# A change to a kernel

A Trainium2 kernel in raw Bass. Each change is traced through the code before it is run; then its result is given, and at the end why.

## The inputs

From the reference program:

~~~python
kernel_name = 'mk_audio_tower_d2_tok_audfeat1024_r4_b1efff'
~~~

The reference program's inputs, by name, type and shape:

~~~text
x: float32 [64, 1, 750]
L0_tok_w1: float32 [32, 1, 15]
L0_tok_b1: float32 [32]
L0_tok_w2: float32 [64, 32, 7]
L0_tok_b2: float32 [64]
L0_tok_w3: float32 [256, 64, 9]
L0_tok_b3: float32 [256]
L0_tok_w4: float32 [256, 8, 3]
L0_tok_b4: float32 [256]
L0_tok_w5: float32 [256, 256, 1]
L0_tok_b5: float32 [256]
L0_tok_rope_freqs: float32 [8]
L0_tok_norm_w: float32 [256]
L0_attn_w_qkv: float32 [768, 256]
L0_attn_b_qkv: float32 [768]
L0_attn_w_o: float32 [256, 256]
L0_attn_b_o: float32 [256]
L0_ffn_w1: float32 [1024, 256]
L0_ffn_conv_w: float32 [1024, 1, 3]
L0_ffn_conv_b: float32 [1024]
L0_ffn_w2: float32 [256, 1024]
L1_attn_Wq: float32 [256, 256]
L1_attn_bq: float32 [256]
L1_attn_Wk: float32 [256, 256]
L1_attn_bk: float32 [256]
L1_attn_Wv: float32 [256, 256]
L1_attn_bv: float32 [256]
L1_attn_Wo: float32 [256, 256]
L1_attn_bo: float32 [256]
L1_ffn_ln1_g: float32 [256]
L1_ffn_ln1_b: float32 [256]
L1_ffn_ln2_g: float32 [256]
L1_ffn_ln2_b: float32 [256]
L1_ffn_wq: float32 [256, 256]
L1_ffn_bq: float32 [256]
L1_ffn_wk: float32 [256, 256]
L1_ffn_bk: float32 [256]
L1_ffn_wv: float32 [256, 256]
L1_ffn_bv: float32 [256]
L1_ffn_wo: float32 [256, 256]
L1_ffn_bo: float32 [256]
L1_ffn_gate_w: float32 [256, 8]
L1_ffn_gate_b: float32 [8]
L1_ffn_w1: float32 [8, 256, 1024]
L1_ffn_b1: float32 [8, 1024]
L1_ffn_w2: float32 [8, 1024, 256]
L1_ffn_b2: float32 [8, 256]
~~~

## The kernel

This version passes the check below. Parts that the changes do not touch are left out, as marked.

~~~python
from contextlib import ExitStack
import numpy as np
import concourse.bass as bass
from concourse import mybir
F32 = mybir.dt.float32
BF16 = mybir.dt.bfloat16
ALU = mybir.AluOpType
ACT = mybir.ActivationFunctionType
AX = mybir.AxisListType
P = 128
B, L = 64, 750
T = 5
D = 256
KC = D // P
NT = 4
BT = B // NT
R = BT * T
N = B * T
C1, K1, S1 = 32, 15, 8
C2, K2, S2 = 64, 7, 4
K3, S3 = 9, 5
TM = P // C1
# ... lines 23 to 46 stand in the diff
        out[name] = (at, n)
        at += n
    return out, at
COL, NCOL = places(COLS)
ROW, NROW = places(ROWS)
CON, NCON = places(CONST)
def tower(nc, a, out):
    with ExitStack() as ctx:
        def sb(name, shape, dt=F32):
            return ctx.enter_context(nc.sbuf_tensor(name, shape, dt))
        sems = {}
        def S(name):
            if name not in sems:
                sems[name] = ctx.enter_context(nc.semaphore(name))
            return sems[name]
        ps = ctx.enter_context(nc.psum_tensor("ps", [P, 8, 512], F32))
        xw = sb("xw", [P, NG, B])
        w1 = sb("w1", [P, NJ, P])
        w2 = sb("w2", [P, 2, P])
# ... lines 66 to 79 stand in the diff
        eb2 = sb("eb2", [E, D])
        cols = sb("cols", [P, NCOL])
        rows = sb("rows", [R, NROW])
        con = sb("con", [P, NCON])
# ... lines 84 to 90 stand in the diff
        def row(name):
            at, n = ROW[name]
            return rows[:, at:at + n]
        def cst(name, p=slice(None)):
            at, n = CON[name]
            return con[p, at:at + n]
        ident = cst("ident")
        ARENA = max(78 * B, 2 * FG * N)
        arena = sb("arena", [P, ARENA])
        H1 = arena[:, 0:25 * B].rearrange("p (u b) -> p u b", b=B)
# ... lines 101 to 109 stand in the diff
        Y = sb("Y", [R, NT, D])
        Z = sb("Z", [R, NT, D])
# ... lines 112 to 122 stand in the diff
        bc = sb("bc", [P, N])
        diag = sb("diag", [R, NT, R])
        st = sb("st", [R, NT, 6])
        mv = sb("mv", [R, NT, 2])
        ve = sb("ve", [R, NT])
        sd = sb("sd", [R, NT])
        rs = sb("rs", [R, NT])
        rt = sb("rt", [R, NT])
# ... lines 131 to 139 stand in the diff
        wsum = sb("wsum", [P, 2])
        wsc = sb("wsc", [P, 2])
        wiv = sb("wiv", [P, 2])
        cwq = sb("cwq", [P, 24])
        lg = sb("lg", [R, NT, E])
        lm = sb("lm", [R, NT])
        oh = sb("oh", [R, NT, E])
        ohT = sb("ohT", [E, N])
        dmask = fq[0:R, 0:E * N].rearrange("p (e i n) -> p e i n", e=E, i=NT)
        mask = arena[:, 0:E * N].rearrange("p (e n) -> p e n", e=E)
# ... lines 150 to 156 stand in the diff
        def _(sp):
            def load(dst, name, sem):
                sp.dma_start(dst, a[name]).then_inc(S(sem), 16)
            load(xw[:], "xw", "ld_x")
            load(w1[:], "w1", "ld_x")
            load(cols[:], "cols", "ld_cols")
            load(con[:], "con", "ld_con")
            load(w2[:], "w2", "ld_w2")
            load(w3[:], "w3", "ld_w3")
            load(w4[:], "w4", "ld_w4")
# ... lines 167 to 177 stand in the diff
                if e >= RING:
                    sp.wait_ge(S("mid_used"), (e - RING + 1) * FG)
                sp.dma_start(ring1[:, e % RING], a["e1"][e]).then_inc(S(f"ld_e{e % RING}"), 16)
                sp.dma_start(ring2[:, e % RING], a["e2"][e]).then_inc(S(f"ld_e{e % RING}"), 16)
            o = out.rearrange("(i b) t d -> (b t) i d", i=NT)
            for i in range(NT):
                sp.wait_ge(S("out_ready"), i + 1)
                sp.dma_start(o[:, i, :], Y[:, i, :]).then_inc(S("stored"), 16)
            sp.wait_ge(S("stored"), 16 * NT)
        @block.gpsimd
        def _(pool):
            n = [0]
            def step(ins):
                n[0] += 1
                ins.then_inc(S("pool_steps"), 1)
            def settle():
                pool.wait_ge(S("pool_steps"), n[0])
            for dst, done in ((H1[:, 0, :], None), (H1[64:128, 24, :], "h1_zeros"), (H2[0:64, 0:4, :], None),
                              (H2[0:64, 28, :], None), (H2[64:128, 0:3, :], None),
                              (H2[64:128, 27:29, :], None), (H3[:, :, 0, :], None), (H3[:, :, 6, :], "h3_zeros")):
                step(nc.gpsimd.memset(dst, 0.0))
# ... lines 199 to 207 stand in the diff
                pool.wait_ge(S("w_scale"), w + 1)
                step(nc.gpsimd.tensor_scalar(src[:], src[:], wsc[:, w:w + 1], ROUND, ALU.mult, ALU.add))
                settle()
                step(nc.gpsimd.tensor_scalar(src[:], src[:], ROUND, 1.0, ALU.subtract, ALU.min))
# ... lines 212 to 214 left out
        def _(act):
            def copy_out(dst, src):
                return nc.scalar.activation(dst, src, ACT.Identity)
            act.wait_ge(S("angles"), 1)
            nc.scalar.activation(cs[:], ang[:], ACT.Sin).then_inc(S("sincos"), 1)
            act.wait_ge(S("ld_cols"), 16)
            act.wait_ge(S("h1_zeros"), 1)
            for j in range(NJ):
                act.wait_ge(S("conv1"), j + 1)
                src = ps[:, j, :].rearrange("p (g b) -> p g b", b=B)
                if j < NJ - 1:
                    nc.scalar.activation(H1[:, 1 + j:23 + j:3, :], src, ACT.Gelu,
                                         bias=col("b1")).then_inc(S("h1"), 1)
                else:
                    nc.scalar.activation(H1[:, 3:22:3, :], src[:, 0:7, :], ACT.Gelu, bias=col("b1"))
                    nc.scalar.activation(H1[0:64, 24, :], src[0:64, 7, :], ACT.Gelu,
                                         bias=col("b1", 0, slice(0, 64))).then_inc(S("h1"), 1)
            act.wait_ge(S("h3_zeros"), 1)
            for q in range(3):
                act.wait_ge(S("conv2"), q + 1)
                src = ps[:, 3 + q, :].rearrange("p (u b) -> p u b", b=B)
                nc.scalar.activation(H2[0:64, 4 + 8 * q:12 + 8 * q, :], src[0:64], ACT.Gelu,
                                     bias=col("b2", 0, slice(0, 64)))
                nc.scalar.activation(H2[64:128, 3 + 8 * q:11 + 8 * q, :], src[64:128], ACT.Gelu,
                                     bias=col("b2", 0, slice(64, 128))).then_inc(S("h2"), 1)
            for m in range(KC):
                act.wait_ge(S("conv3"), m + 1)
                nc.scalar.activation(H3[:, m, 1:6, :], ps[:, 6 + m, 0:N].rearrange("p (t b) -> p t b", b=B),
                                     ACT.Gelu, bias=col("b3", m)).then_inc(S("h3"), 1)
            for m in range(KC):
                act.wait_ge(S("conv4"), m + 1)
                nc.scalar.activation(H4[:, m, :].rearrange("p (b t) -> p t b", t=T),
                                     ps[:, m, 0:N].rearrange("p (t b) -> p t b", b=B),
                                     ACT.Gelu, bias=col("b4", m)).then_inc(S("h4"), 1)
# ... lines 249 to 252 left out
            act.wait_ge(S("ld_f1"), 16)
            nc.scalar.activation(f1q[:], f1[:], ACT.Abs, accum_out=wsum[:, 0:1])
            act.wait_ge(S("ld_f2"), 16)
# ... lines 256 to 262 stand in the diff
                nc.scalar.activation(sd[:], ve[:], ACT.Sqrt).then_inc(S(tag + "_root"), 1)
            def half_T(tag, affine=None):
                act.wait_ge(S(tag + "_turned"), 1)
                if affine:
                    nc.scalar.activation(ZT[:, 0, :], ps[:, 0, 0:N], ACT.Identity, bias=col(affine[1], 0),
                                         scale=col(affine[0], 0)).then_inc(S(tag + "_T"), 1)
                else:
                    copy_out(ZT[:, 0, :], ps[:, 0, 0:N]).then_inc(S(tag + "_T"), 1)
# ... lines 271 to 282 stand in the diff
            for g in range(FG):
                act.wait_ge(S("hid_scaled"), g + 1)
                nc.scalar.activation(hidc[:, g, :], hid[:, g, :], ACT.Identity, bias=col("cb", g),
                                     scale=cwq[:, 3 * g + 1:3 * g + 2]).then_inc(S("tap1"), 1)
# ... lines 287 to 323 stand in the diff
            copy_out(ohT[:], ps[0:E, 3, 0:N]).then_inc(S("oh_T"), 1)
            for e in range(0, E, 2):
                act.wait_ge(S("mask_bc"), e + 1)
                copy_out(mask[:, e, :], ps[:, 4 + e % 4, 0:N]).then_inc(S("mask_a"), 1)
            for u in range(E * FG):
# ... lines 329 to 331 left out
                nc.scalar.activation(mid[:, u % MID, :], ps[:, u % 4, 0:N], ACT.Relu,
                                     bias=col("eb1", u)).then_inc(S("mid_relu"), 1)
            act.wait_ge(S("moe"), 1)
            copy_out(yT[:, 0, :], ps[:, 6, 0:N]).then_inc(S("moe_T"), 1)
        @block.vector
        def _(dve):
            n = [0]
            def step(ins):
                n[0] += 1
                ins.then_inc(S("dve_steps"), 1)
            def settle():
                dve.wait_ge(S("dve_steps"), n[0])
# ... lines 344 to 351 stand in the diff
            settle()
            step(V_.tensor_scalar(trn[:, 0, :], ang[:, 0, :], 1.0 / (2 * PI), 0.25, ALU.mult, ALU.add))
            step(V_.tensor_scalar(trn[:, 1, :], ang[:, 1, :], 1.0 / (2 * PI), None, ALU.mult))
            settle()
            step(V_.tensor_scalar(trn[:], trn[:], ROUND, None, ALU.add))
            settle()
            step(V_.tensor_scalar(trn[:], trn[:], ROUND, None, ALU.subtract))
            settle()
            for c in TURN:
                step(V_.scalar_tensor_tensor(out=ang[:], in0=trn[:], scalar=-c, in1=ang[:],
                                             op0=ALU.mult, op1=ALU.add))
                settle()
# ... lines 364 to 373 stand in the diff
                V_.tensor_tensor(Y[:, 2 * h:2 * h + 2, :], ps[0:R, 2 + h, :].rearrange("p (i d) -> p i d", i=2),
                                 b5, ALU.add).then_inc(S("conv5_biased"), 1)
            dve.wait_ge(S("sincos"), 1)
            dve.wait_ge(S("h5"), 2)
            yv = Y[:].rearrange("p i (h k c) -> p (i h) k c", h=HB, c=2)
# ... lines 379 to 386 stand in the diff
            step(V_.tensor_tensor(zv[:, :, :, 1], yv[:, :, :, 0], sinb, ALU.mult))
            settle()
            step(V_.tensor_tensor(zv[:, :, :, 0], zv[:, :, :, 0], t0, ALU.subtract))
            V_.tensor_tensor(zv[:, :, :, 1], zv[:, :, :, 1], t1, ALU.add).then_inc(S("roped"), 1)
            def inverse_root(tag):
                dve.wait_ge(S(tag + "_root"), 1)
                step(V_.reciprocal(rs[:], sd[:]))
                settle()
                step(V_.tensor_tensor(rt[:], rs[:], rs[:], ALU.mult))
                settle()
                step(V_.tensor_tensor(rt[:], rt[:], ve[:], ALU.mult))
                settle()
                step(V_.tensor_scalar(rt[:], rt[:], -0.5, 1.5, ALU.mult, ALU.add))
# ... lines 400 to 407 left out
            V_.tensor_scalar(cwq[:], cols[:, COL["cw"][0]:COL["cw"][0] + 24], wiv[:, 0:1], None,
                             ALU.mult).then_inc(S("w_scale"), 2)
            dve.wait_ge(S("squares"), 1)
            V_.tensor_scalar(ve[:], ve[:], 1.0 / D, 1e-8, ALU.mult, ALU.add).then_inc(S("rms_var"), 1)
# ... lines 412 to 416 left out
            def layernorm(tag, bias=None, dst=Z):
# ... lines 418 to 423 left out
                V_.tensor_scalar(ve[:], mv[:, :, 1], 1e-5, None, ALU.add).then_inc(S(tag + "_var"), 1)
                dve.wait_ge(S(tag + "_var"), 1)
                inverse_root(tag)
                for i in range(NT):
                    V_.tensor_scalar(dst[:, i, :], X[:, i, :], mv[:, i, 0:1], rs[:, i:i + 1],
                                     ALU.subtract, ALU.mult).then_inc(S(tag + "_z"), 1)
                if bias:
                    dve.wait_ge(S(tag + "_z"), NT)
                    step(V_.tensor_tensor(X[:], X[:], row(bias).unsqueeze(1).to_broadcast([R, NT, D]), ALU.add))
                    settle()
            def half_T(tag, affine=None):
                dve.wait_ge(S(tag + "_turned"), 2)
                if affine:
                    V_.tensor_scalar(ZT[:, 1, :], ps[:, 1, 0:N], col(affine[0], 1), col(affine[1], 1),
# ... lines 438 to 470 stand in the diff
                step(V_.reciprocal(qs[:], amax[:]))
                step(V_.tensor_scalar(iv[:], amax[:], 1.0 / 127.0, None, ALU.mult))
                settle()
                step(V_.tensor_scalar(qs[:], qs[:], 127.0, None, ALU.mult))
                settle()
            def diagonal(sc, tag):
                V_.tensor_tensor(diag[:], ident[0:R, 0:R].unsqueeze(1).to_broadcast([R, NT, R]),
                                 sc[:].unsqueeze(2).to_broadcast([R, NT, R]), ALU.mult).then_inc(S(tag), 1)
            layernorm("ln1")
            dve.wait_ge(S("ln1_z"), NT)
            step(V_.tensor_reduce(amax[:], Z[:], AX.X, ALU.max, apply_absolute_value=True))
# ... lines 482 to 488 left out
            V_.tensor_scalar(Zq[:], Z[:], -128.0, None, ALU.max).then_inc(S("zq"), 1)
# ... lines 490 to 495 left out
            for g in range(FG):
                dve.wait_ge(S("ff1"), g + 1)
                V_.tensor_tensor(hid[:, g, :], ps[:, FFB[g], 0:N], bc[:], ALU.mult).then_inc(S("hid_scaled"), 1)
            dve.wait_ge(S("hid_scaled"), FG)
            for g in range(FG):
# ... lines 501 to 507 left out
                V_.scalar_tensor_tensor(out=dst[:, :, 0:T - 1], in0=src[:, :, 1:T],
                                        scalar=cwq[:, 3 * g + 2:3 * g + 3], in1=dst[:, :, 0:T - 1],
                                        op0=ALU.mult, op1=ALU.add).then_inc(S("conv_done"), 1)
# ... lines 511 to 522 left out
            for g in range(FG):
                step(V_.tensor_tensor(hid[:, g, :], hid[:, g, :], bc[:], ALU.mult))
            settle()
            step(V_.tensor_scalar(hid[:], hid[:], ROUND, None, ALU.add))
            settle()
            step(V_.tensor_scalar(hid[:], hid[:], ROUND, 127.0, ALU.subtract, ALU.min))
            settle()
            V_.tensor_scalar(hq[:], hid[:], -128.0, None, ALU.max).then_inc(S("hq"), 1)
            for i in range(NT):
                dve.wait_ge(S("ff2"), i // 2 + 1)
                step(V_.scalar_tensor_tensor(out=X[:, i, :], in0=ps[0:R, 2 + i // 2, (i % 2) * D:(i % 2 + 1) * D],
# ... lines 534 to 596 stand in the diff
            dve.wait_ge(S("logits"), 1)
            step(V_.tensor_tensor(lg[:], ps[0:R, 2, 0:NT * E].rearrange("p (i e) -> p i e", i=NT),
                                  row("gb").unsqueeze(1).to_broadcast([R, NT, E]), ALU.add))
            settle()
            step(V_.tensor_reduce(lm[:], lg[:], AX.X, ALU.max))
            settle()
            step(V_.tensor_tensor(lg[:], lg[:], lm[:].unsqueeze(2).to_broadcast([R, NT, E]), ALU.is_equal))
            settle()
            step(V_.tensor_tensor(lg[:], lg[:], cst("rank", slice(0, R)).unsqueeze(1).to_broadcast([R, NT, E]),
                                  ALU.mult))
            settle()
            step(V_.tensor_reduce(lm[:], lg[:], AX.X, ALU.max))
            settle()
            V_.tensor_tensor(oh[:], lg[:], lm[:].unsqueeze(2).to_broadcast([R, NT, E]),
                             ALU.is_equal).then_inc(S("onehot"), 1)
            dve.wait_ge(S("onehot"), 1)
            for e in range(E):
                V_.tensor_tensor(dmask[:, e], identb[0:R, 0:R].unsqueeze(1).to_broadcast([R, NT, R]),
                                 oh[:, :, e].unsqueeze(2).to_broadcast([R, NT, R]),
                                 ALU.mult).then_inc(S("mask_diag"), 1)
# ... lines 617 to 619 left out
            dve.wait_ge(S("mask_a"), E // 2)
            dve.wait_ge(S("mask_v"), E // 2)
            for u in range(E * FG):
                dve.wait_ge(S("mid_relu"), u + 1)
                V_.tensor_tensor(mid[:, u % MID, :], mid[:, u % MID, :], mask[:, u // FG, :],
                                 ALU.mult).then_inc(S("mid"), 1)
            dve.wait_ge(S("moe"), 2)
            V_.tensor_copy(yT[:, 1, :], ps[:, 7, 0:N]).then_inc(S("moe_T"), 1)
            for h in range(2):
                dve.wait_ge(S("moe_turned"), h + 1)
                V_.tensor_tensor(Y[:, 2 * h:2 * h + 2, :], ps[0:R, h, :].rearrange("p (i d) -> p i d", i=2),
                                 Y[:, 2 * h:2 * h + 2, :], ALU.add).then_inc(S("out_ready"), 2)
        @block.tensor
        def _(pe):
            mm = nc.tensor.matmul
            pe.wait_ge(S("ld_x"), 32)
            for j in range(NJ):
                mm(ps[:, j, :], w1[:, j, :], xw[:], start=True, stop=True).then_inc(S("conv1"), 1)
            pe.wait_ge(S("ld_w2"), 16)
            pe.wait_ge(S("h1"), NJ)
# ... lines 640 to 646 left out
            pe.wait_ge(S("h2"), 3)
# ... lines 648 to 660 left out
            def token_major(bank, lhs, rhs, sem, nk=KC):
                for i in range(NT):
                    for k in range(nk):
                        ins = mm(ps[0:R, bank + i // 2, (i % 2) * D:(i % 2 + 1) * D],
                                 lhs(k, i), rhs(k), start=(k == 0), stop=(k == nk - 1))
                    if i % 2:
                        ins.then_inc(S(sem), 1)
            def tile(x):
                return lambda k, i: x[:, k, i * R:(i + 1) * R]
            token_major(2, tile(H4), lambda k: w5[:, k, :], "conv5")
            pe.wait_ge(S("ones"), 1)
            pe.wait_ge(S("w_sums"), 1)
            mm(ps[:, 4, 0:2], ones[:], wsum[:], start=True, stop=True).then_inc(S("w_total"), 1)
            def turn(src, tag, wait):
                pe.wait_ge(S("ld_con"), 16)
                for k in range(KC):
                    for i in range(NT):
                        if k == 0:
                            pe.wait_ge(S(wait), i + 1)
# ... lines 680 to 723 stand in the diff
                    ins = nc.tensor.transpose(ps[:, k, :].bitcast(BF16)[:, i * R:(i + 1) * R],
                                              Zq[:, i, k * P:(k + 1) * P], identb[0:R, 0:R])
                ins.then_inc(S("zq_turned"), 1)
            pe.wait_ge(S("iv1_diag"), 1)
            mm(ps[:, 2, 0:N], ones[0:R, :], diag[:], start=True, stop=True).then_inc(S("iv1_bc"), 1)
            pe.wait_ge(S("zq_T"), 2)
            pe.wait_ge(S("w_ternary"), 2)
            for g in range(FG):
                if g >= 5:
                    pe.wait_ge(S("hid_scaled"), g - 4)
                for k in range(KC):
                    ins = mm(ps[:, FFB[g], 0:N], f1q[:, k * FF + g * P:k * FF + (g + 1) * P], ZqT[:, k, :],
# ... lines 736 to 738 left out
            for i in range(NT):
                ins = nc.tensor.transpose(ps[0:R, 0, i * P:(i + 1) * P], mx1[:, i * R:(i + 1) * R], ident)
            ins.then_inc(S("mx1_turned"), 1)
            pe.wait_ge(S("qs2_diag"), 1)
# ... lines 743 to 803 stand in the diff
            for i in range(NT):
                for k in range(KC):
                    ins = mm(ps[0:R, 2, i * E:(i + 1) * E], ZT[:, k, i * R:(i + 1) * R], gw[:, k, :],
# ... lines 807 to 809 left out
            for i in range(NT):
                ins = nc.tensor.transpose(ps[0:E, 3, i * R:(i + 1) * R], oh[:, i, :], ident[0:R, 0:R])
            ins.then_inc(S("oh_turned"), 1)
            for e in range(E):
# ... lines 814 to 816 left out
                mm(ps[:, 4 + e % 4, 0:N], onesb[0:R, :], dmask[:, e], start=True, stop=True).then_inc(S("mask_bc"), 1)
            pe.wait_ge(S("oh_T"), 1)
            pe.wait_ge(S("mask_a"), E // 2)
            pe.wait_ge(S("mask_v"), E // 2)
# ... lines 821 to 823 left out
            for u in range(E * FG + LAG):
                if u < E * FG:
                    e, g = u // FG, u % FG
                    if g == 0:
                        pe.wait_ge(S(f"ld_e{e % RING}"), 32 * (e // RING + 1))
# ... lines 829 to 852 left out
def _turned(w):
    o, i = w.shape
    return np.ascontiguousarray(w.T.reshape(i // P, P, o).transpose(1, 0, 2))
def _halves(v):
    return v.reshape(-1, P).T
def _layout(x):
# ... lines 859 to 870 left out
    for t in range(TM):
        for s in range(2):
            k = t + 4 * s - 1
            if k >= 0:
                w[t, :, s, :, :] = f["L0_tok_w2"][:, :, k].T[:, None, :]
    a["w2"] = w.reshape(P, 2, P)
    w = np.zeros((2, C2, 5, D), np.float32)
    for k in range(K3):
        w[k % 2, :, k // 2, :] = f["L0_tok_w3"][:, :, k].T
    a["w3"] = w.reshape(P, 5, D)
    w = np.zeros((P, KC, 3, P), np.float32)
    for g in range(D // 8):
        m, c = g // 16, (g % 16) * 8
# ... lines 884 to 898 stand in the diff
    a["eb2"] = f["L1_ffn_b2"]
# ... lines 900 to 926 stand in the diff
    return {k: np.ascontiguousarray(v) for k, v in a.items()}
def kernel(**inputs):
# ... lines 929 to 936 left out
    out = nc.dram_tensor("out", (B, T, D), F32, kind="ExternalOutput").ap()
# ... lines 938 to 940 left out
~~~

## The check

Each version is built for the chip and then run in the instruction-level simulator with its race detector on. The run must end, and the outputs must be finite and agree with the reference within bounds. A version can fail by a data race, a semaphore race, a deadlock, NaN or inf, wrong values, a read of memory that it has not written, or a refusal by the build. The simulator fills memory that was never written with NaN and refuses most reads of bytes that still belong to an earlier tile. The race detector takes semaphore waits and drains, with what follows from them, as order. Queue order serves between TensorE's matmuls and transposes, except in the row-tile case below; on another engine it does not order a compute instruction's write after an earlier compute instruction's read, whatever the distance. It also counts as data races, when nothing orders them, two engines on one PSUM bank and 32-partition quadrant, reads included; two matmuls from different row tiles of one tiling mode into one bank and quadrant; and two Pool instructions in which different Q7 cores both read or both write the same 16 partitions, the cores being counted from each operand's start partition. A wait on an engine's compute instruction covers its earlier compute instructions. Most reads of SBUF or PSUM bytes last written under another tensor's name are refused, padding included.

## Change 1, to the kernel above

~~~diff
--- before.py
+++ after.py
@@ -23,24 +23,24 @@
 NG, NJ = 8, 3
 WIN = NJ * TM * S1
 L1, L2 = 94, 24
-HA, DA = 8, 32
-HB, DB = 16, 16
+HA = 8
+HB = 16
+DB = D // HB
 FF = 1024
 FG = FF // P
 E = 8
-RING = 3
+RING = 4
 ROUND = 12582912.0
-BIG = 1e30
 PI = float(np.pi)
 TURN = [6.28125]
 TURN.append(float((np.float32(2 * np.pi - TURN[0]).view(np.uint32) & np.uint32(0xFFFFF000)).view(np.float32)))
 TURN.append(float(np.float32(2 * np.pi - TURN[0] - TURN[1])))
-COLS = [("b1", 1), ("b2", 1), ("b3", 2), ("b4", 2), ("bq0", 2), ("bk0", 2), ("cw", 24), ("cb", 8),
-        ("bq1", 2), ("bk1", 2), ("g1", 2), ("h1", 2), ("bq2", 2), ("bk2", 2), ("g2", 2), ("h2", 2),
+COLS = [("b1", 1), ("b2", 1), ("b3", 2), ("b4", 2), ("cw", 24), ("cb", 8),
+        ("g1", 2), ("h1", 2), ("g2", 2), ("h2", 2),
         ("eb1", 64)]
-ROWS = [("b5", D), ("nw", D), ("bv0", D), ("bo0", D), ("bv1", D), ("bo1", D), ("bv2", D), ("bo2", D),
+ROWS = [("b5", D), ("nw", D), ("bo0", D), ("bo1", D), ("bo2", D),
         ("gb", E), ("fr", 8)]
-CONST = [("ident", P), ("same", R), ("ohq", R), ("ohk", NT * R), ("par", 2), ("tpos", 1), ("rank", E)]
+CONST = [("ident", P), ("tpos", 1), ("rank", E)]
 def places(table):
     at, out = 0, {}
     for name, n in table:
@@ -66,14 +66,13 @@
         w3 = sb("w3", [P, 5, D])
         w4 = sb("w4", [P, KC, 3, P])
         w5 = sb("w5", [P, KC, D])
-        wqkv0 = sb("wqkv0", [P, KC, 3 * D])
-        wo0 = sb("wo0", [P, KC, D])
+        wqkv = [sb(f"wqkv{l}", [P, KC, 2, 3 * P]) for l in range(3)]
+        wo = [sb(f"wo{l}", [P, KC, D]) for l in range(3)]
+        bqkv = sb("bqkv", [P, 3, 3 * P])
         f1 = sb("f1", [P, KC * FF])
         f2 = sb("f2", [P, FG * D])
         fq = sb("fq", [P, 2 * KC * FF], BF16)
         f1q, f2q = fq[:, 0:KC * FF], fq[:, KC * FF:]
-        wA = sb("wA", [P, KC, 4 * D])
-        wB = sb("wB", [P, KC, 4 * D])
         gw = sb("gw", [P, KC, E])
         ring1 = sb("ring1", [P, RING, KC, FF])
         ring2 = sb("ring2", [P, RING, FG, D])
@@ -84,7 +83,6 @@
         identb = sb("identb", [P, P], BF16)
         ones = sb("ones", [P, P])
         onesb = sb("onesb", [P, P], BF16)
-        ohb = sb("ohb", [P, R + NT * R], BF16)
         def col(name, i=0, p=slice(None)):
             at = COL[name][0] + i
             return cols[p, at:at + 1]
@@ -101,9 +99,9 @@
         H2 = arena[:, 25 * B:54 * B].rearrange("p (u b) -> p u b", b=B)
         H3 = arena[:, 54 * B:68 * B].rearrange("p (m u b) -> p m u b", m=KC, b=B)
         H4 = arena[:, 68 * B:78 * B].rearrange("p (m n) -> p m n", m=KC)
-        SC = NT * NT * R
-        prob = [arena[0:R, i * SC:(i + 1) * SC] for i in range(2)]
-        probT = [arena[0:R, (2 + i) * SC:(3 + i) * SC] for i in range(2)]
+        prod = arena[:, 0:T * T * P].rearrange("p (i j f) -> p i j f", i=T, j=T)
+        ropet = arena[0:R, NT * D:2 * NT * D].rearrange("p (c h k) -> p c h k", c=2, k=8)
+        junk = arena[0:R, 0:NT * D].rearrange("p (i d) -> p i d", i=NT)
         hid = arena[:, 0:FG * N].rearrange("p (g n) -> p g n", g=FG)
         hidc = arena[:, FG * N:2 * FG * N].rearrange("p (g n) -> p g n", g=FG)
         X = sb("X", [R, NT, D])
@@ -112,11 +110,9 @@
         Zq = sb("Zq", [R, NT, D], BF16)
         ZT = sb("ZT", [P, KC, N])
         ZqT = sb("ZqT", [P, KC, N], BF16)
-        QT = sb("QT", [P, KC, N])
-        KT = sb("KT", [P, KC, 2, N])
-        V = sb("V", [R, NT, HB, DB + 1])
-        V0 = sb("V0", [R, NT, D])
-        O = sb("O", [R, NT, D])
+        QKV = sb("QKV", [P, T, 3, P])
+        SC = sb("SC", [P, T, T, 8])
+        smax = sb("smax", [P, T, 8])
         OT = sb("OT", [P, KC, N])
         hq = sb("hq", [P, FG, N], BF16)
         mx1 = sb("mx1", [P, N])
@@ -131,9 +127,6 @@
         amax = sb("amax", [R, NT])
         qs = sb("qs", [R, NT])
         iv = sb("iv", [R, NT])
-        smax = sb("smax", [R, HB])
-        rsum = sb("rsum", [R, 2, HB])
-        parb = sb("parb", [P, 2, KC, 2])
         ang = sb("ang", [R, 2, 8])
         trn = sb("trn", [R, 2, 8])
         cs = sb("cs", [R, 2, 8])
@@ -150,7 +143,6 @@
         MID = 4
         mid = arena[:, E * N:(E + MID) * N].rearrange("p (e n) -> p e n", e=MID)
         yT = arena[:, (E + MID) * N:(E + MID + KC) * N].rearrange("p (e n) -> p e n", e=KC)
-        bvv = [sb(f"bvv{li}", [R, 2 * HB, DB]) for li in range(2)]
         FFB = [3, 4, 5, 6, 7, 3, 4, 5]
         block = ctx.enter_context(nc.Block())
         @block.sync
@@ -167,11 +159,14 @@
             load(w5[:], "w5", "ld_w5")
             sp.dma_start(rows[:], a["rows"].partition_broadcast(R)).then_inc(S("ld_rows"), 16)
             load(f1[:], "f1", "ld_f1")
-            load(wqkv0[:], "wqkv0", "ld_qkv0")
-            load(wo0[:], "wo0", "ld_wo0")
+            for h in range(2):
+                sp.dma_start(bqkv[64 * h:64 * h + 64], a["bqkv"][h].partition_broadcast(64)).then_inc(S("ld_bqkv"), 16)
+            load(wqkv[0][:], "wqkv0", "ld_a0")
+            load(wo[0][:], "wo0", "ld_a0")
             load(f2[:], "f2", "ld_f2")
-            load(wA[:], "wA", "ld_wA")
-            load(wB[:], "wB", "ld_wB")
+            for l in (1, 2):
+                load(wqkv[l][:], f"wqkv{l}", f"ld_a{l}")
+                load(wo[l][:], f"wo{l}", f"ld_a{l}")
             load(gw[:], "gw", "ld_gw")
             load(eb2[:], "eb2", "ld_gw")
             for e in range(E):
@@ -199,9 +194,8 @@
                 settle()
                 if done:
                     pool.sem_inc(S(done), 1)
-            nc.gpsimd.memset(ones[:], 1.0)
-            nc.gpsimd.memset(onesb[:], 1.0)
-            step(nc.gpsimd.memset(V[:, :, :, DB:DB + 1], 1.0))
+            step(nc.gpsimd.memset(ones[:], 1.0))
+            step(nc.gpsimd.memset(onesb[:], 1.0))
             settle()
             pool.sem_inc(S("ones"), 1)
             for w, (src, dst) in enumerate(((f1, f1q), (f2, f2q))):
@@ -256,7 +250,7 @@
             nc.scalar.activation(f2q[:], f2[:], ACT.Abs, accum_out=wsum[:, 1:2]).then_inc(S("w_sums"), 1)
             act.wait_ge(S("roped"), 1)
             for i in range(NT):
-                ins = nc.scalar.activation(V0[:, i, :], Z[:, i, :], ACT.Square, accum_out=ve[:, i:i + 1])
+                ins = nc.scalar.activation(junk[:, i], Z[:, i, :], ACT.Square, accum_out=ve[:, i:i + 1])
             ins.then_inc(S("squares"), 1)
             def root(tag):
                 act.wait_ge(S(tag + "_var"), 1)
@@ -271,12 +265,11 @@
             root("rms")
             root("ln0")
             half_T("ln0")
-            for m in range(KC):
-                act.wait_ge(S("q0"), m + 1)
-                nc.scalar.activation(QT[:, m, :], ps[:, 2 + m, 0:N], ACT.Identity,
-                                     bias=col("bq0", m)).then_inc(S("q0_T"), 1)
-            act.wait_ge(S("out0"), 1)
-            copy_out(OT[:, 0, :], ps[:, 0, 0:N]).then_inc(S("out0_T"), 1)
+            def attended(l):
+                act.wait_ge(S("mixed"), 2 * l + 1)
+                copy_out(OT[:].rearrange("p h (b t) -> p t h b", t=T)[:, 0:4],
+                         ps[:, 5, :].rearrange("p (t h b) -> p t h b", t=4, h=2)).then_inc(S("mixed_T"), 1)
+            attended(0)
             root("ln1")
             act.wait_ge(S("zq_turned"), 1)
             copy_out(ZqT[:, 0, :], ps[:, 0, :].bitcast(BF16)[:, 0:N]).then_inc(S("zq_T"), 1)
@@ -287,37 +280,17 @@
             for g in range(FG):
                 act.wait_ge(S("conv_done"), g + 1)
                 nc.scalar.activation(hid[:, g, :], hidc[:, g, :], ACT.Silu).then_inc(S("silu"), 1)
-            def softmax_attention(tag):
-                for m in range(KC):
-                    act.wait_ge(S(tag + "_q"), m + 1)
-                    nc.scalar.activation(QT[:, m, :], ps[:, 2 + m, 0:N], ACT.Identity,
-                                         bias=col("bq" + tag[-1], m)).then_inc(S(tag + "_q_T"), 1)
-                def exps(i):
-                    act.wait_ge(S(tag + "_less"), i + 1)
-                    nc.scalar.activation(prob[i % 2], prob[i % 2], ACT.Exp,
-                                         scale=DB ** -0.5).then_inc(S(tag + "_exp"), 1)
-                def turned(i):
-                    act.wait_ge(S(tag + "_ptr"), i + 1)
-                    if i >= 2:
-                        act.wait_ge(S(tag + "_av"), i - 1)
-                    copy_out(probT[i % 2].rearrange("p (k n) -> p k n", k=4)[:, 0:3, :],
-                             ps[0:R, 4 * (i % 2):4 * (i % 2) + 3, 0:4 * R]).then_inc(S(tag + "_pT"), 1)
-                    copy_out(probT[i % 2].rearrange("p (k n) -> p k n", k=4)[:, 3, :],
-                             ps[0:R, 4 * (i % 2) + 3, 0:4 * R]).then_inc(S(tag + "_pT"), 1)
-                exps(0)
-                for i in range(NT):
-                    if i + 1 < NT:
-                        exps(i + 1)
-                    turned(i)
-                act.wait_ge(S(tag + "_oturned"), 1)
-                copy_out(OT[:, 0, :], ps[:, 0, 0:N]).then_inc(S(tag + "_o_T"), 1)
+            def softmax_attention(l):
+                act.wait_ge(S("less"), l)
+                nc.scalar.activation(SC[:], SC[:], ACT.Exp, scale=DB ** -0.5).then_inc(S("exp"), 1)
+                attended(l)
             root("ln2")
             half_T("ln2")
-            softmax_attention("att1")
+            softmax_attention(1)
             root("pre")
             root("ln3")
             half_T("ln3", ("g1", "h1"))
-            softmax_attention("att2")
+            softmax_attention(2)
             root("ln4")
             half_T("ln4", ("g2", "h2"))
             act.wait_ge(S("oh_turned"), 1)
@@ -344,8 +317,6 @@
             V_ = nc.vector
             dve.wait_ge(S("ld_con"), 16)
             V_.tensor_copy(identb[:], ident).then_inc(S("const_bf"), 1)
-            V_.tensor_copy(ohb[:, 0:R], cst("ohq")).then_inc(S("const_bf"), 1)
-            V_.tensor_copy(ohb[:, R:], cst("ohk")).then_inc(S("const_bf"), 1)
             dve.wait_ge(S("ld_rows"), 16)
             for s in range(2):
                 step(V_.tensor_scalar(ang[:, s, :], row("fr"), cst("tpos", slice(0, R)), None, ALU.mult))
@@ -364,10 +335,6 @@
             step(V_.tensor_scalar(ang[:, 0, :], ang[:, 0, :], PI / 2, None, ALU.add))
             settle()
             V_.tensor_scalar(ang[:], ang[:], 3.1415925, -3.1415925, ALU.min, ALU.max).then_inc(S("angles"), 1)
-            dve.wait_ge(S("ld_cols"), 16)
-            for li, nm in enumerate(("bk1", "bk2")):
-                for m in range(KC):
-                    step(V_.tensor_scalar(parb[:, li, m, :], cst("par"), col(nm, m), None, ALU.mult))
             b5 = row("b5").unsqueeze(1).to_broadcast([R, 2, D])
             for h in range(2):
                 dve.wait_ge(S("conv5"), h + 1)
@@ -379,8 +346,7 @@
             zv = Z[:].rearrange("p i (h k c) -> p (i h) k c", h=HB, c=2)
             cosb = cs[:, 0, :].unsqueeze(1).to_broadcast([R, NT * HB, 8])
             sinb = cs[:, 1, :].unsqueeze(1).to_broadcast([R, NT * HB, 8])
-            t0 = O[:].rearrange("p i d -> p (i d)")[:, 0:512].rearrange("p (h k) -> p h k", k=8)
-            t1 = O[:].rearrange("p i d -> p (i d)")[:, 512:1024].rearrange("p (h k) -> p h k", k=8)
+            t0, t1 = ropet[:, 0], ropet[:, 1]
             step(V_.tensor_tensor(t0, yv[:, :, :, 1], sinb, ALU.mult))
             step(V_.tensor_tensor(t1, yv[:, :, :, 1], cosb, ALU.mult))
             step(V_.tensor_tensor(zv[:, :, :, 0], yv[:, :, :, 0], cosb, ALU.mult))
@@ -438,33 +404,56 @@
                                      ALU.mult, ALU.add).then_inc(S(tag + "_T"), 1)
                 else:
                     V_.tensor_copy(ZT[:, 1, :], ps[:, 1, 0:N]).then_inc(S(tag + "_T"), 1)
-            def add_out(sem, banks, nxt):
+            def add_out(sem, before, banks):
                 for h in range(2):
-                    dve.wait_ge(S(sem), h + 1)
+                    dve.wait_ge(S(sem), before + h + 1)
                     step(V_.tensor_tensor(X[:, 2 * h:2 * h + 2, :],
                                           ps[0:R, banks + h, :].rearrange("p (i d) -> p i d", i=2),
                                           X[:, 2 * h:2 * h + 2, :], ALU.add))
                 settle()
             layernorm("ln0", "bo0")
             half_T("ln0")
-            for m in range(KC):
-                dve.wait_ge(S("k0"), m + 1)
-                V_.tensor_scalar(KT[:, m, 0, :], ps[:, 4 + m, 0:N], col("bk0", m), None,
-                                 ALU.add).then_inc(S("k0_T"), 1)
-            for h in range(2):
-                dve.wait_ge(S("v0"), h + 1)
-                V_.tensor_tensor(V0[:, 2 * h:2 * h + 2, :], ps[0:R, 6 + h, :].rearrange("p (i d) -> p i d", i=2),
-                                 row("bv0").unsqueeze(1).to_broadcast([R, 2, D]),
-                                 ALU.add).then_inc(S("v0_sb"), 1)
-            for c in range(2):
-                dve.wait_ge(S("s0"), c + 1)
-                V_.tensor_tensor(prob[c].rearrange("p (k u q) -> p k u q", k=4, u=4),
-                                 ps[0:R, 4 * c:4 * c + 4, 0:4 * R].rearrange("p k (u q) -> p k u q", u=4),
-                                 cst("same", slice(0, R)).unsqueeze(1).unsqueeze(1).to_broadcast([R, 4, 4, R]),
-                                 ALU.mult).then_inc(S("s0_sb"), 1)
-            dve.wait_ge(S("out0"), 2)
-            V_.tensor_copy(OT[:, 1, :], ps[:, 1, 0:N]).then_inc(S("out0_T"), 1)
-            add_out("o0", 2, None)
+            def attention(l, heads, bank_out):
+                hh = heads // 2
+                dh = D // heads
+                for t in range(T):
+                    dve.wait_ge(S("qkv"), T * l + t + 1)
+                    step(V_.tensor_tensor(QKV[:, t].rearrange("p c f -> p (c f)"), ps[:, t, 0:3 * P], bqkv[:, l, :],
+                                          ALU.add))
+                settle()
+                for i in range(T):
+                    step(V_.tensor_tensor(prod[:, i], QKV[:, i, 0:1, :].to_broadcast([P, T, P]),
+                                          QKV[:, :, 1, :], ALU.mult))
+                settle()
+                sc = SC[:, :, :, 0:hh]
+                scf = SC[:].rearrange("p i j h -> p (i j h)")[:, 0:T * T * hh]
+                scv = scf.rearrange("p (i j h) -> p i j h", i=T, j=T)
+                step(V_.tensor_reduce(scf, prod.rearrange("p i j f -> p (i j f)")
+                                      .rearrange("p (x d) -> p x d", d=dh), AX.X, ALU.add))
+                settle()
+                if l:
+                    step(V_.tensor_reduce(smax[:], scv.rearrange("p i j h -> p i h j"), AX.X, ALU.max))
+                    settle()
+                    V_.tensor_tensor(scv, scv, smax[:].unsqueeze(2).to_broadcast([P, T, T, hh]),
+                                     ALU.subtract).then_inc(S("less"), 1)
+                    dve.wait_ge(S("exp"), l)
+                    step(V_.tensor_reduce(smax[:], scv.rearrange("p i j h -> p i h j"), AX.X, ALU.add))
+                    settle()
+                    step(V_.reciprocal(smax[:], smax[:]))
+                    settle()
+                    step(V_.tensor_tensor(scv, scv, smax[:].unsqueeze(2).to_broadcast([P, T, T, hh]), ALU.mult))
+                    settle()
+                for i in range(T):
+                    V_.tensor_tensor(prod[:, i].rearrange("p j (h d) -> p j h d", h=hh),
+                                     QKV[:, :, 2, :].rearrange("p j (h d) -> p j h d", h=hh),
+                                     scv[:, i].unsqueeze(3).to_broadcast([P, T, hh, dh]),
+                                     ALU.mult).then_inc(S("weighted"), 1)
+                dve.wait_ge(S("mixed"), 2 * l + 2)
+                V_.tensor_copy(OT[:].rearrange("p h (b t) -> p h b t", t=T)[:, :, :, 4],
+                               ps[:, 6, 0:P].rearrange("p (h b) -> p h b", h=2)).then_inc(S("mixed_T"), 1)
+                add_out("projected", 2 * l, bank_out)
+            dve.wait_ge(S("ld_bqkv"), 32)
+            attention(0, HA, 0)
             def act_scale(tag):
                 step(V_.tensor_scalar(amax[:], amax[:], 1e-5, None, ALU.max))
                 settle()
@@ -534,63 +523,16 @@
                                              scalar=iv[:, i:i + 1], in1=X[:, i, :],
                                              op0=ALU.mult, op1=ALU.add))
             settle()
-            def softmax_attention(tag, li):
-                nm = "bk1" if li == 0 else "bk2"
-                for m in range(KC):
-                    dve.wait_ge(S(tag + "_k"), m + 1)
-                    for par in range(2):
-                        ins = V_.tensor_scalar(KT[:, m, par, :], ps[:, 4 + m, 0:N], con[:, CON["par"][0] + par:CON["par"][0] + par + 1],
-                                               parb[:, li, m, par:par + 1], ALU.mult, ALU.add)
-                    ins.then_inc(S(tag + "_k_T"), 1)
-                for h in range(2):
-                    dve.wait_ge(S(tag + "_v"), h + 1)
-                    V_.tensor_tensor(V[:, 2 * h:2 * h + 2, :, 0:DB].rearrange("p i h d -> p (i h) d"),
-                                     ps[0:R, 6 + h, :].rearrange("p (x d) -> p x d", d=DB),
-                                     bvv[li][:], ALU.add).then_inc(S(tag + "_v_sb"), 1)
-                def less_max(i):
-                    dve.wait_ge(S(tag + "_s"), i + 1)
-                    s = ps[0:R, 4 * (i % 2):4 * (i % 2) + 4, 0:4 * R].rearrange("p k (u n) -> p k u n", u=4)
-                    if i >= 1:
-                        dve.wait_ge(S(tag + "_less"), i)
-                    step(V_.tensor_reduce(smax[:].rearrange("p (k u) -> p k u", k=4), s, AX.X, ALU.max))
-                    settle()
-                    if i >= 2:
-                        dve.wait_ge(S(tag + "_ptr"), i - 1)
-                    V_.tensor_tensor(prob[i % 2].rearrange("p (k u n) -> p k u n", k=4, u=4), s,
-                                     smax[:].rearrange("p (k u) -> p k u", k=4).unsqueeze(3).to_broadcast([R, 4, 4, R]),
-                                     ALU.subtract).then_inc(S(tag + "_less"), 1)
-                def normalise(i):
-                    dve.wait_ge(S(tag + "_av"), i + 1)
-                    av = ps[0:R, 4 * (i % 2), 0:HB * (DB + 1)].rearrange("p (h d) -> p h d", h=HB)
-                    step(V_.reciprocal(rsum[:, i % 2, :], av[:, :, DB]))
-                    settle()
-                    V_.tensor_tensor(O[:, i, :].rearrange("p (h d) -> p h d", h=HB), av[:, :, 0:DB],
-                                     rsum[:, i % 2, :].unsqueeze(2).to_broadcast([R, HB, DB]),
-                                     ALU.mult).then_inc(S(tag + "_o"), 1)
-                less_max(0)
-                less_max(1)
-                for i in range(NT):
-                    normalise(i)
-                    if i + 2 < NT:
-                        less_max(i + 2)
-                dve.wait_ge(S(tag + "_oturned"), 2)
-                V_.tensor_copy(OT[:, 1, :], ps[:, 1, 0:N]).then_inc(S(tag + "_o_T"), 1)
-                add_out(tag + "_wo", 2, None)
-            for li in range(2):
-                for h in range(2):
-                    step(V_.tensor_copy(bvv[li][:].rearrange("p (i h) d -> p i (h d)", i=2)[:, h, :],
-                                        row("bv%d" % (li + 1))))
-            settle()
             layernorm("ln2", "bo1")
             half_T("ln2")
-            softmax_attention("att1", 0)
+            attention(1, HB, 0)
             step(V_.tensor_copy(Y[:], X[:]))
             settle()
             layernorm("pre", dst=X)
             dve.wait_ge(S("pre_z"), NT)
             layernorm("ln3", "bo2")
             half_T("ln3", ("g1", "h1"))
-            softmax_attention("att2", 1)
+            attention(2, HB, 0)
             step(V_.tensor_tensor(Y[:], Y[:], X[:], ALU.add))
             layernorm("ln4")
             half_T("ln4", ("g2", "h2"))
@@ -680,44 +622,27 @@
                         ins = nc.tensor.transpose(ps[:, k, i * R:(i + 1) * R], src[:, i, k * P:(k + 1) * P],
                                                   ident[0:R, 0:R])
                     ins.then_inc(S(tag), 1)
-            def project(w, at, bank, sem):
-                for m in range(KC):
+            turn(Z, "ln0_turned", "ln0_z")
+            def attention(l, ln):
+                pe.wait_ge(S(f"ld_a{l}"), 32)
+                pe.wait_ge(S(ln + "_T"), 2)
+                for t in range(T):
                     for k in range(KC):
-                        ins = mm(ps[:, bank + m, 0:N], w[:, k, at + m * P:at + (m + 1) * P], ZT[:, k, :],
-                                 start=(k == 0), stop=(k == 1))
-                    ins.then_inc(S(sem), 1)
-            turn(Z, "ln0_turned", "ln0_z")
-            pe.wait_ge(S("ld_qkv0"), 16)
-            pe.wait_ge(S("ln0_T"), 2)
-            project(wqkv0, 0, 2, "q0")
-            project(wqkv0, D, 4, "k0")
-            token_major(6, tile(ZT), lambda k: wqkv0[:, k, 2 * D:3 * D], "v0")
-            pe.wait_ge(S("q0_T"), 2)
-            pe.wait_ge(S("k0_T"), 2)
-            for c in range(2):
-                if c == 1:
-                    pe.wait_ge(S("v0_sb"), 2)
-                for ti in range(2):
-                    i = 2 * c + ti
-                    for m in range(KC):
-                        for h in range(4):
-                            ins = mm(ps[0:R, 4 * c + h, (2 * ti + m) * R:(2 * ti + m + 1) * R],
-                                     KT[32 * h:32 * h + 32, m, 0, i * R:(i + 1) * R],
-                                     QT[32 * h:32 * h + 32, m, i * R:(i + 1) * R], start=True, stop=True)
-                ins.then_inc(S("s0"), 1)
-            pe.wait_ge(S("s0_sb"), 2)
-            for m in range(KC):
-                for i in range(NT):
-                    for h in range(4):
-                        ins = mm(ps[32 * h:32 * h + 32, m, i * R:(i + 1) * R],
-                                 V0[:, i, (4 * m + h) * DA:(4 * m + h + 1) * DA],
-                                 prob[i // 2][:, (4 * h + 2 * (i % 2) + m) * R:(4 * h + 2 * (i % 2) + m + 1) * R],
-                                 start=True, stop=True)
-                ins.then_inc(S("out0"), 1)
-            pe.wait_ge(S("ld_wo0"), 16)
-            pe.wait_ge(S("out0_T"), 2)
-            token_major(2, tile(OT), lambda k: wo0[:, k, :], "o0")
-            pe.wait_ge(S("const_bf"), 3)
+                        for h in range(2):
+                            ins = mm(ps[64 * h:64 * h + 64, t, 0:3 * P], ZT[:, k, t:N:T], wqkv[l][:, k, h, :],
+                                     start=(k == 0), stop=(k == 1))
+                    ins.then_inc(S("qkv"), 1)
+                for i in range(T):
+                    pe.wait_ge(S("weighted"), T * l + i + 1)
+                    for j in range(T):
+                        ins = mm(ps[:, 5 + i // 4, (i % 4) * P:(i % 4 + 1) * P], prod[:, i, j, :], ident,
+                                 start=(j == 0), stop=(j == T - 1))
+                    if i >= 3:
+                        ins.then_inc(S("mixed"), 1)
+                pe.wait_ge(S("mixed_T"), 2 * l + 2)
+                token_major(0, tile(OT), lambda k: wo[l][:, k, :], "projected")
+            attention(0, "ln0")
+            pe.wait_ge(S("const_bf"), 1)
             pe.wait_ge(S("zq"), 1)
             for k in range(KC):
                 for i in range(NT):
@@ -743,61 +668,10 @@
             mm(ps[:, 1, 0:N], ones[0:R, :], diag[:], start=True, stop=True).then_inc(S("qs2_bc"), 1)
             pe.wait_ge(S("hq"), 1)
             token_major(2, tile(hq), lambda k: f2q[:, k * D:(k + 1) * D], "ff2", FG)
-            def softmax_attention(tag, ln, w):
-                turn(Z, ln + "_turned", ln + "_z")
-                pe.wait_ge(S(ln + "_T"), 2)
-                project(w, 0, 2, tag + "_q")
-                project(w, D, 4, tag + "_k")
-                token_major(6, tile(ZT), lambda k: w[:, k, 2 * D:3 * D], tag + "_v")
-                pe.wait_ge(S(tag + "_q_T"), 2)
-                pe.wait_ge(S(tag + "_k_T"), 2)
-                def scores(i):
-                    s = 4 * (i % 2)
-                    if i == 1:
-                        pe.wait_ge(S(tag + "_v_sb"), 2)
-                    if i >= 2:
-                        pe.wait_ge(S(tag + "_o"), i - 1)
-                    for h in range(4):
-                        r = slice(32 * h, 32 * h + BT)
-                        mm(ps[0:R, s + h, 0:4 * R], ohb[r, 0:R], ohb[r, R:R + 4 * R], start=True, stop=True)
-                    for m in range(KC):
-                        for h in range(4):
-                            r = slice(32 * h, 32 * h + 32)
-                            ins = mm(ps[0:R, s + h, 2 * m * R:2 * (m + 1) * R], QT[r, m, i * R:(i + 1) * R],
-                                     KT[r, m, :, i * R:(i + 1) * R], start=False, stop=True,
-                                     skip_group_check=True)
-                    ins.then_inc(S(tag + "_s"), 1)
-                def values(i):
-                    s = 4 * (i % 2)
-                    pe.wait_ge(S(tag + "_exp"), i + 1)
-                    for j in range(HB):
-                        ins = nc.tensor.transpose(ps[0:R, s + j // 4, (j % 4) * R:(j % 4 + 1) * R],
-                                                  prob[i % 2][:, j * R:(j + 1) * R], ident[0:R, 0:R])
-                    ins.then_inc(S(tag + "_ptr"), 1)
-                    pe.wait_ge(S(tag + "_pT"), 2 * (i + 1))
-                    for j in range(HB):
-                        h = 2 * (j // 4) + j % 2 + 8 * (j % 4 // 2)
-                        ins = mm(ps[0:R, s, h * (DB + 1):(h + 1) * (DB + 1)], probT[i % 2][:, j * R:(j + 1) * R],
-                                 V[:, i, h, :], start=True, stop=True)
-                    ins.then_inc(S(tag + "_av"), 1)
-                scores(0)
-                scores(1)
-                for i in range(NT):
-                    values(i)
-                    if i + 2 < NT:
-                        scores(i + 2)
-                pe.wait_ge(S(tag + "_o"), NT)
-                for k in range(KC):
-                    for i in range(NT):
-                        ins = nc.tensor.transpose(ps[:, k, i * R:(i + 1) * R], O[:, i, k * P:(k + 1) * P],
-                                                  ident[0:R, 0:R])
-                    ins.then_inc(S(tag + "_oturned"), 1)
-                pe.wait_ge(S(tag + "_o_T"), 2)
-                token_major(2, tile(OT), lambda k: w[:, k, 3 * D:4 * D], tag + "_wo")
-            pe.wait_ge(S("ld_wA"), 16)
-            softmax_attention("att1", "ln2", wA)
-            pe.wait_ge(S("ld_wB"), 16)
-            softmax_attention("att2", "ln3", wB)
+            turn(Z, "ln2_turned", "ln2_z")
+            attention(1, "ln2")
+            turn(Z, "ln3_turned", "ln3_z")
+            attention(2, "ln3")
             turn(Z, "ln4_turned", "ln4_z")
             pe.wait_ge(S("ld_gw"), 32)
             pe.wait_ge(S("ln4_T"), 2)
@@ -884,15 +758,19 @@
         w[c:c + 8, m, :, c:c + 8] = f["L0_tok_w4"][g * 8:g * 8 + 8].transpose(1, 2, 0)
     a["w4"] = w
     a["w5"] = _turned(f["L0_tok_w5"][:, :, 0])
-    by_head = np.arange(D).reshape(DA, HA).T.ravel()
-    qkv = np.concatenate([f["L0_attn_w_qkv"][s * D + by_head] for s in range(3)], 0)
-    bqkv = [f["L0_attn_b_qkv"][s * D + by_head] for s in range(3)]
-    a["wqkv0"] = _turned(qkv)
+    by_head = np.arange(D).reshape(D // HA, HA).T.ravel()
+    a0 = f["L0_attn_w_qkv"].reshape(3, D, D)[:, by_head]
+    b0 = f["L0_attn_b_qkv"].reshape(3, D)[:, by_head]
+    qkv = [a0, np.stack([f["L1_attn_W" + c] for c in "qkv"]), np.stack([f["L1_ffn_w" + c].T for c in "qkv"])]
+    bias = [b0, np.stack([f["L1_attn_b" + c] for c in "qkv"]), np.stack([f["L1_ffn_b" + c] for c in "qkv"])]
+    for l in range(3):
+        a[f"wqkv{l}"] = qkv[l].reshape(3, 2, P, KC, P).transpose(4, 3, 1, 0, 2).reshape(P, KC, 2, 3 * P)
+    a["bqkv"] = np.stack(bias).reshape(3, 3, 2, P).transpose(2, 0, 1, 3).reshape(2, 3, 3 * P)
     a["wo0"] = _turned(f["L0_attn_w_o"])
+    a["wo1"] = _turned(f["L1_attn_Wo"])
+    a["wo2"] = _turned(f["L1_ffn_wo"].T)
     a["f1"] = _turned(f["L0_ffn_w1"]).reshape(P, -1)
     a["f2"] = _turned(f["L0_ffn_w2"]).reshape(P, -1)
-    a["wA"] = np.concatenate([_turned(f["L1_attn_W" + c]) for c in "qkvo"], 2)
-    a["wB"] = np.concatenate([_turned(f["L1_ffn_w" + c].T) for c in "qkvo"], 2)
     a["gw"] = _turned(f["L1_ffn_gate_w"].T)
     a["e1"] = np.ascontiguousarray(f["L1_ffn_w1"].reshape(E, KC, P, FF).transpose(0, 2, 1, 3))
     a["e2"] = np.ascontiguousarray(f["L1_ffn_w2"].reshape(E, FG, P, D).transpose(0, 2, 1, 3))
@@ -900,27 +778,20 @@
     c = {
         "b1": np.tile(f["L0_tok_b1"], TM)[:, None], "b2": np.tile(f["L0_tok_b2"], 2)[:, None],
         "b3": _halves(f["L0_tok_b3"]), "b4": _halves(f["L0_tok_b4"]),
-        "bq0": _halves(bqkv[0]), "bk0": _halves(bqkv[1]),
         "cw": f["L0_ffn_conv_w"].reshape(FG, P, 3).transpose(1, 0, 2).reshape(P, 24),
         "cb": _halves(f["L0_ffn_conv_b"]),
-        "bq1": _halves(f["L1_attn_bq"]), "bk1": _halves(f["L1_attn_bk"]),
         "g1": _halves(f["L1_ffn_ln1_g"]), "h1": _halves(f["L1_ffn_ln1_b"]),
-        "bq2": _halves(f["L1_ffn_bq"]), "bk2": _halves(f["L1_ffn_bk"]),
         "g2": _halves(f["L1_ffn_ln2_g"]), "h2": _halves(f["L1_ffn_ln2_b"]),
         "eb1": _halves(f["L1_ffn_b1"]),
     }
     a["cols"] = np.concatenate([c[n] for n, _ in COLS], 1)
-    r = {"b5": f["L0_tok_b5"], "nw": f["L0_tok_norm_w"], "bv0": bqkv[2], "bo0": f["L0_attn_b_o"],
-         "bv1": f["L1_attn_bv"], "bo1": f["L1_attn_bo"], "bv2": f["L1_ffn_bv"], "bo2": f["L1_ffn_bo"],
+    r = {"b5": f["L0_tok_b5"], "nw": f["L0_tok_norm_w"], "bo0": f["L0_attn_b_o"],
+         "bo1": f["L1_attn_bo"], "bo2": f["L1_ffn_bo"],
          "gb": f["L1_ffn_gate_b"], "fr": f["L0_tok_rope_freqs"]}
     a["rows"] = np.concatenate([r[n] for n, _ in ROWS])
     p = np.arange(P)
-    q = np.arange(R)
     con = {
-        "ident": np.eye(P), "same": (p[:, None] // T == q[None] // T) * 1.0,
-        "ohq": (p[:, None] % 32 == q[None] // T) * 1.0,
-        "ohk": np.tile((p[:, None] % 32 != q[None] // T) * -BIG, (1, NT)),
-        "par": np.stack([(p // DB % 2 == 0), (p // DB % 2 == 1)], 1) * 1.0,
+        "ident": np.eye(P),
         "tpos": (p % T)[:, None] * 1.0, "rank": np.tile(E - np.arange(E), (P, 1)) * 1.0,
     }
     a["con"] = np.concatenate([con[n] for n, _ in CONST], 1).astype(np.float32)
~~~

### Trace

1. Inventory, in diff order.
 - Constants: `RING` 3→4, `BIG` and `DA` go, `DB = D // HB` = 16; COLS, ROWS and CONST shrink.
 - SBUF: `wqkv[l]` [128,2,2,384], `wo[l]`, `bqkv`, `QKV` [128,5,3,128], `SC`, `smax`; arena views `prod`, `ropet`, `junk`. QT, KT, V, V0, O, bvv, parb and ohb go.
 - Sync: `ld_bqkv`, `ld_a0..2`. Pool: `ones` and `onesb` become steps.
 - ACT: Square into `junk`, `attended`, Exp over `SC`.
 - DVE: `const_bf` 3→1, `ld_cols` wait removed, `add_out` takes a base count, new `attention`.
 - PE: new `attention`: banks 0-4 qkv, 5-6 mixed, 0-1 projected.
 - Host: weight and bias layouts.

2. Space, bytes per partition. Inputs and convolution weights xw to w5: 2048+1536+1024+5120+3072+2048 = 14848. wqkv 18432, wo 6144, bqkv 4608: 44032. f1, f2, fq: 68608. gw 64, rings 4·8192·2 = 65536: 134208. eb2 1024, cols 440, rows 5184, con 548, identb/ones/onesb 1024: 142428. arena 5120·4 = 20480: 162908. X, Y, Z 12288, Zq 2048, ZT 2560, ZqT 1280: 181084. QKV 7680, SC and smax 960, OT 2560, hq 5120: 197404. mx1, bc, diag, ohT 5120 and about 830 of small tensors: about 203350. The Trainium skill's SBUF page leaves about 208 KiB (212992) after the DMA scratch. About 9.6 KB spare.

3. Ring of four. Expert 4 reloads slot 0 after `mid_used` ≥ (4-4+1)·8 = 8; expert 7 after 32. PE waits `32 * (e // RING + 1)`: 32 for e=0..3, 64 for e=4..7. Each load waits for the previous occupant's use, so the counts agree.

4. Does DVE read `cols` unordered after losing its `ld_cols` wait? First visible use is `cwq`. DVE waited for `conv5`; PE reached that after `h1`, and ACT incremented `h1` after `act.wait_ge(S("ld_cols"), 16)`. That chain orders the load.

5. `const_bf` now gets one increment, and PE waits 1. Pool's memsets of ones and onesb are both counted before `settle()` and `sem_inc(S("ones"))`. No wait is left short.

6. Rope scratch. `ropet` is arena columns 1024..2047 on 80 partitions, c=2, h=64, k=8, matching [80,64,8]. It overwrites H1/H2 bytes, read by PE before conv5; DVE has waited conv5 2. `junk` is columns 0..1023, written after `roped`, disjoint from `ropet`. Later `prod` (0..3199) is written by DVE after `squares`, which follows `roped`, so the t0/t1 reads and the ACT writes are both finished.

7. Projection. `ZT[:, k, t:N:T]` picks b=0..63 at token t, 64 columns; the rhs is 384 wide, within a bank. Output is `ps[64h:64h+64, t, 0:384]`. Sequence per t: k0h0 start, k0h1 start, k1h0, k1h1. Does the second start clear the first group's bits? By the skill's PSUM page the zero region covers only written quadrants: 0-1 versus 2-3. The open groups stay independent. K is 128, so these are column tiles rather than different row tiles.

8. Bank reuse. Banks 0-1 held ln0 transposes, and PE waits `ln0_T` 2. Banks 2-4 held conv5 and w_total, read by DVE before it made Z. Banks 5-7 were read by ACT during the convolutions. DVE reads bank t only after `qkv` 5l+t+1, while PE is on t+1 or later, in other banks. No bank meeting appears.

9. Host layout. reshape(3,2,128,2,128) is (c,h,f,k,p); transposed it is (p,k,h,c,f), as PE indexes it. The bias becomes (h,l,c,f), 64 partitions per half, and DVE waits 32. Layer 0 keeps the by_head ordering; layer 2 transposes its weights as before. Q, K, V sit at c = 0, 1, 2.

10. Scores. For i=0, 2, 4, `prod[:, i]` is q_i times all five k rows, [128,5,128]. Layer 0 reduces 3200 values by dh=32 to 100, layers 1-2 by 16 to 200, exactly SC. `scv` is reshaped from the contiguous prefix, so the compact hh=4 form is consistent; strided `sc` is unused. Layer 0 previously had neither softmax nor scale, so leaving them out is equivalent. Layer 1's Exp reads all 200 values, all written.

11. Softmax. Max over j goes to smax [128,5,8], settled; subtraction increments `less` to 1, then 2. ACT waits l, then increments `exp`; DVE waits l. Overwriting smax with the sum follows the subtraction through ACT. The reciprocal and multiply each have a settle. Patterns have at most three free dimensions, as the replaced operations had, and every DVE operation has at most one PSUM input.

12. Weighted values. Each `prod[:, i]` overwrite follows the settled reduction and increments `weighted`; PE waits 5l+i+1: 1, 2, 3, 4, 5 in layer 0, up to 15. The matmul against ident gives out[f, h·64+b], summed over j. Within bank 5, group i=1 starts only after i=0 is complete, and cleared bits do not erase data.

13. `mixed` increments at i=3 and i=4. ACT waits 2l+1 and reads bank 5; DVE waits 2l+2 and reads bank 6. Might the shared `mixed_T` be met early? PE needs 2l+2, every increment so far (2, 4, 6), and neither engine can enter layer l+1 without PE. The wait cannot be met by a substitute.

14. ACT writes OT tokens 0..3 and DVE token 4, interleaved at stride 5 but disjoint in bytes. The ranges enclose each other, so this rests on the detector comparing elements; the actual accesses do not overlap.

15. Projection out reuses banks 0-1 after DVE read QKV. `projected` gets two per layer, and add_out waits 2l+h+1. The following PE writes wait for `zq`, `ln3_z` or `ln4_z`, after add_out settled. QKV and SC are rewritten in layer l+1 only after `mixed` covered all weighted operations.

16. Arena later. hid and hidc follow DVE's `mixed` wait; ACT's hidc follows `hid_scaled`. Layer 1's `prod` comes after ff2, hence after the `hq` read. The silu wait is in lines left out. Mask and mid follow layer 2's PE reads through `mask_bc`. No removed name remains in printed code.

17. No fault is found. The riskiest new access is the shared use of OT and banks 5-6, closed by `pe.wait_ge(S("mixed_T"), 2 * l + 2)`; remaining doubt lies in how finely interleaved writes and the two open half-bank groups are judged. The forecast is a pass.

Verdict before the run: it passes the check (chance of passing: 83 in 100).

### Result

The version passed the check.

## Why change 1 passed

A near version failed with a semaphore race:

~~~text
SemaphoreRace: SP (I-69) increments semaphore 103:ld_w2 from 16 to 32 and is not ordered after PE (I-1091)'s wait for it >= 16, which can be met by SP (I-56) (incremented it to 16) and also by this update: on hardware the wait may pass after either.
~~~

From that version to this one:

~~~diff
--- before.py
+++ after.py
@@ -162,10 +162,10 @@
             for h in range(2):
                 sp.dma_start(bqkv[64 * h:64 * h + 64], a["bqkv"][h].partition_broadcast(64)).then_inc(S("ld_bqkv"), 16)
-            load(wqkv[0][:], "wqkv0", "ld_w0")
-            load(wo[0][:], "wo0", "ld_w0")
+            load(wqkv[0][:], "wqkv0", "ld_a0")
+            load(wo[0][:], "wo0", "ld_a0")
             load(f2[:], "f2", "ld_f2")
             for l in (1, 2):
-                load(wqkv[l][:], f"wqkv{l}", f"ld_w{l}")
-                load(wo[l][:], f"wo{l}", f"ld_w{l}")
+                load(wqkv[l][:], f"wqkv{l}", f"ld_a{l}")
+                load(wo[l][:], f"wo{l}", f"ld_a{l}")
             load(gw[:], "gw", "ld_gw")
             load(eb2[:], "eb2", "ld_gw")
@@ -625,5 +625,5 @@
             turn(Z, "ln0_turned", "ln0_z")
             def attention(l, ln):
-                pe.wait_ge(S(f"ld_w{l}"), 32)
+                pe.wait_ge(S(f"ld_a{l}"), 32)
                 pe.wait_ge(S(ln + "_T"), 2)
                 for t in range(T):
~~~

The easiest place to break is the name of a semaphore built in a loop, because `S(name)` returns the existing semaphore whenever the name is already in `sems`. `load(w2[:], "w2", "ld_w2")` already owns `ld_w2`.

The near version spelled the attention loads `f"ld_w{l}"`. At l = 2 this put the `wqkv[2]` and `wo[2]` loads on that same semaphore. SP has no printed wait between these loads, so the update from 16 to 32 was ordered neither after PE's `pe.wait_ge(S("ld_w2"), 16)` nor after the increments which that wait counted. The message names that pair. The rule comes from the message: a wait must not be one that can also be met by an increment ordered neither after the wait nor after the increments it counted. The Trainium skill's DMA page gives the chip side: completions of two DMAs in flight on one semaphore can fill the count early. By count, `pe.wait_ge(S(f"ld_w{l}"), 32)` at l = 2 would also fall short of the 48 that three loads produce (not run).

In the passing version `f"ld_a{l}"` gives `ld_a0`, `ld_a1` and `ld_a2`, names no other printed load uses. Each receives exactly two increments of 16, and `pe.wait_ge(S(f"ld_a{l}"), 32)` needs both. `ld_w2` keeps its single load.

The trace in hindsight. The forecast was right. The space sum recounts to about 203350 bytes, and the counts for `mixed`, `mixed_T`, `projected` and `mid_used` hold.

The gap is an omission: step 1 lists `ld_a0..2`, but no step asks whether those generated names are new or checks the 32 that PE waits for. The risk shown by the near run was therefore not closed. Steps 7 to 15 carried the forecast on the attention data flow. The result settles, for the checker only, step 14's interleaved OT writes and step 7's two open half-bank groups. Step 16 left the silu wait open, and step 8's reader of the `w_total` bank also stands in left-out lines.

To carry over. When a change adds semaphores named by a formatted string and looked up in a shared cache, write out every generated name, compare it with the existing ones, and check that the increments on it sum to the count waited for, or that each further one is ordered after the wait or after the increments it counted.
